# A change to a kernel

A Trainium2 kernel in raw Bass. Each change is traced through the code before it is run; then its result is given, and at the end why.

## The inputs

From the reference program:

~~~python
kernel_name = 'mk_audio_tower_d1_tok_audfeat256_r4_011a84'
~~~

The reference program's inputs, by name, type and shape:

~~~text
x: float32 [8, 375, 64]
L0_tok_l_in_w: float32 [192, 64]
L0_tok_l_in_b: float32 [192]
L0_tok_l_out_w: float32 [64, 64]
L0_tok_l_out_b: float32 [64]
L0_tok_ln1_g: float32 [64]
L0_tok_ln1_b: float32 [64]
L0_tok_ff_w1: float32 [256, 64]
L0_tok_ff_b1: float32 [256]
L0_tok_ff_w2: float32 [64, 256]
L0_tok_ff_b2: float32 [64]
L0_tok_ln2_g: float32 [64]
L0_tok_ln2_b: float32 [64]
L0_tok_m_in_w: float32 [192, 64]
L0_tok_m_in_b: float32 [192]
L0_tok_m_out_w: float32 [64, 64]
L0_tok_m_out_b: float32 [64]
L0_attn_W_Q: float32 [64, 64]
L0_attn_W_K: float32 [64, 64]
L0_attn_W_V: float32 [64, 64]
L0_ffn_Wq_pk: float32 [64, 512]
L0_ffn_pk_keys: float32 [2, 64, 8, 32]
L0_ffn_Wq: float32 [64, 512]
L0_ffn_keys_table: float32 [32768, 64]
L0_ffn_values_table: float32 [32768, 64]
L0_ffn_Wo: float32 [512, 64]
~~~

## The kernel

This version passes the check below. Parts that the changes do not touch are left out, as marked.

~~~python
from contextlib import ExitStack
import concourse.bass as bass
from concourse import mybir
import numpy as np
ALU = mybir.AluOpType
ACT = mybir.ActivationFunctionType
AX = mybir.AxisListType
F32 = mybir.dt.float32
F16 = mybir.dt.float16
BF16 = mybir.dt.bfloat16
B, L, D = 8, 375, 64
NPAIR = B // 2
KSIZE = 32
LOUT = L - KSIZE + 1
NF = L // 2 + 1
S = NF + 1
XCH = 3
XROWS = L // XCH
H = 8
DH = D // H
QT = ((0, 95), (95, 94))
EPS = 1e-5
TT = ((0, 128), (128, 128), (256, 88))
NT = len(TT)
DFF = 4 * D
NKEY = 64
TOPK = 16
DKEY = 32
NCH = NKEY * NKEY // 128
NCAND = 100
NEG = -3.0e38
FAR = -30000.0
DELTA = 5e-7
CONST = {}
# ... lines 35 to 39 left out
NCONST = _at
WT = {}
# ... lines 42 to 46 left out
NWT = _at
BIAS = {n: i for i, n in enumerate(("bq1", "bk1", "bv1", "bo1", "g1", "b1", "fb1a", "fb1b", "fb2", "g2", "b2",
                                    "bq2", "bk2", "bv2", "bo2"))}
NBIAS = len(BIAS)
def audio_tower(nc, consts, xrows, xcols, weights, biases, pkw, wq, wo, tables, out):
    with ExitStack() as ctx:
        def sb(name, shape, dt=F32):
            return ctx.enter_context(nc.sbuf_tensor(name, shape, dt))
        ps = ctx.enter_context(nc.psum_tensor("ps", [128, 8, 512], F32))
# ... lines 56 to 61 left out
        def const(name):
            return cst[:, CONST[name][0]:CONST[name][1]]
        def weight(name):
            return wts[:, WT[name][0]:WT[name][1]]
        def bias(name):
            return bia[:, BIAS[name]:BIAS[name] + 1]
# ... lines 68 to 70 left out
def token_mixer(nc, ps, hT, const, weight, bias, epst, cst, wts, bia, consts, xrows, xcols, weights, biases):
    with ExitStack() as ctx:
        def sb(name, shape, dt=F32):
            return ctx.enter_context(nc.sbuf_tensor(name, shape, dt))
        def sem(name):
            return ctx.enter_context(nc.semaphore(name))
# ... lines 77 to 81 left out
        qT = sb("qT", [128, NPAIR, S])
# ... lines 83 to 88 left out
        P = sb("P", [95, 2, 4, S])
        Z = sb("Z", [95, 2, 4])
        rz = sb("rz", [95, 2, 4])
        PT = sb("PT", [95, 2, 2, 4 * 95])
# ... lines 93 to 116 left out
        exp_done, ptr_done, pt_ready, rz_ready = sem("exp_done"), sem("ptr_done"), sem("pt_ready"), sem("rz_ready")
# ... lines 118 to 128 left out
        ahead = (score_done, on_ready, oT_ready, pt_ready, ptr_done, rz_ready, exp_done, ot_mm)
        two = [slice(0, 2), slice(2, 4)]
        def bank2(b, width=S):
            return ps[:, b, 0:2 * width].rearrange("p (a s) -> p a s", a=2)
        with nc.Block() as block:
            @block.sync
            def _(sp_):
                for count in ahead:
                    sp_.sem_inc(count, 1)
                sp_.dma_start(xr[:, :, :].rearrange("p c n -> p (c n)"), xrows.rearrange("p c b d -> p (c b d)")).then_inc(s_x, 16)
                sp_.dma_start(cst[:, :], consts).then_inc(s_const, 16)
                sp_.dma_start(xT[:, :, :], xcols).then_inc(s_x, 16)
            @block.gpsimd
            def _(pool):
                pool.wait_ge(s_x, 32)
                nc.gpsimd.tensor_copy(src[:, :, 0:1], xT[:, :, L - 1:L]).then_inc(last_done, 1)
                pool.wait_ge(k_ready, 2)
                with pool.Fori(0, NPAIR) as p:
                    pool.wait_ge(score_done, 8 * p + 1)
                    nc.gpsimd.tensor_copy(kp[:, :], kT[:, bass.ds(p, 1), :].rearrange("p a s -> p (a s)")).then_inc(kp_ready, 1)
# ... lines 149 to 338 left out
            def _(dve):
                V = nc.vector
# ... lines 341 to 369 left out
                    def normalise(t):
                        qt, b2, hf = t // 4, (t // 2) % 2, t % 2
                        n = QT[qt][1]
                        dve.wait_ge(pv_done, 8 * p + t + 1)
                        if t % 4 == 0:
                            dve.wait_ge(ot_mm, 2 * p + t // 4 + 1)
                        V.tensor_tensor(On[0:n, 64 * b2 + 32 * hf:64 * b2 + 32 * hf + 32].rearrange("p (h d) -> p h d", h=4),
                                        ps[0:n, 6 + hf, 0:32].rearrange("p (h d) -> p h d", h=4),
                                        rz[0:n, hf, :, None].to_broadcast([n, 4, DH]), ALU.mult).then_inc(on_ready, 1)
# ... lines 379 to 475 left out
def retention(nc, ps, hT, x2T, epst, const, weight):
    with ExitStack() as ctx:
        def sb(name, shape, dt=F32):
            return ctx.enter_context(nc.sbuf_tensor(name, shape, dt))
        def sem(name):
            return ctx.enter_context(nc.semaphore(name))
# ... lines 482 to 495 left out
        def flat(a):
            return a.rearrange("p a s -> p (a s)")
        with nc.Block() as block:
# ... lines 499 to 555 left out
            def _(act):
                def deviations(k):
                    for p in range(NPAIR):
                        act.wait_ge(cen_done, NPAIR * k + p + 1)
                        nc.scalar.activation(sqr[:, p, :], cen[:, p, :], ACT.Square).then_inc(sqr_done, 1)
                    for p in range(NPAIR):
                        act.wait_ge(var_mm, NPAIR * k + p + 1)
                        nc.scalar.activation(rstd[:, p, :], ps[:, 4 + p, 0:LOUT], ACT.Sqrt, bias=epst[:, :]).then_inc(std_done, 1)
                deviations(0)
                for w in range(2):
                    for p in range(NPAIR):
                        act.wait_ge(raw_mm, NPAIR * w + p + 1)
                        nc.scalar.activation(raw[:, w, p, :], ps[:, 4 * w + p, 0:LOUT], ACT.Copy).then_inc(raw_ready, 1)
                for t, (t0, n) in enumerate(TT):
                    act.wait_ge(v_mm, t + 1)
                    nc.scalar.activation(rv[0:n, t, :], ps[0:n, t, :], ACT.Copy).then_inc(v_ready, 1)
                deviations(1)
            @block.gpsimd
            def _(pool):
                for w in range(2):
                    for p in range(NPAIR):
                        pool.wait_ge(raw_ready, NPAIR * w + p + 1)
                        if w == 1:
                            pool.wait_ge(rot_ready, p + 1)
                        nc.gpsimd.tensor_tensor(rcos[:, p, :], raw[:, w, p, :], const("cos"), ALU.mult).then_inc(cos_done, 1)
            @block.vector
            def _(dve):
                V = nc.vector
                def layer_norm(k):
                    for p in range(NPAIR):
                        dve.wait_ge(mean_mm, NPAIR * k + p + 1)
                        V.tensor_tensor(cen[:, p, :], hT[:, p, :], ps[:, p, 0:LOUT], ALU.subtract).then_inc(cen_done, 1)
                    for p in range(NPAIR):
                        dve.wait_ge(std_done, NPAIR * k + p + 1)
                        V.reciprocal(rstd[:, p, :], rstd[:, p, :]).then_inc(rstd_done, 1)
                        dve.wait_ge(rstd_done, NPAIR * k + p + 1)
                        V.tensor_tensor(x2T[:, p, :], cen[:, p, :], rstd[:, p, :], ALU.mult).then_inc(ln_done, 1)
                layer_norm(0)
                for w in range(2):
                    for p in range(NPAIR):
                        dve.wait_ge(rot_mm, NPAIR * w + p + 1)
                        dve.wait_ge(cos_done, NPAIR * w + p + 1)
                        V.tensor_tensor(raw[:, w, p, :], ps[:, 4 * w + p, 0:LOUT], const("sin"), ALU.mult).then_inc(sin_done, 1)
                        dve.wait_ge(sin_done, NPAIR * w + p + 1)
                        V.tensor_tensor(rqk[:, w, p, :], raw[:, w, p, :], rcos[:, p, :], ALU.add).then_inc(rot_ready, 1)
                def decay(b):
                    for t, (t0, n) in enumerate(TT):
                        dve.wait_ge(score_mm, NT * b + t + 1)
                        if b >= 2:
                            dve.wait_ge(ret_mm, b - 1)
                        V.tensor_tensor(dec[0:n, b % 2, t, 0:LOUT - t0], ps[0:n, 3 * (b % 2) + t, 0:LOUT - t0],
                                        const("decay")[0:n, 0:LOUT - t0], ALU.mult).then_inc(dec_ready, 1)
                def add(b):
                    rows = slice(64 * (b % 2), 64 * (b % 2) + 64)
                    dve.wait_ge(ret_mm, b + 1)
                    V.tensor_tensor(hT[rows, b // 2, :], hT[rows, b // 2, :], ps[rows, 6 + b % 2, 0:LOUT], ALU.add).then_inc(ret_done, 1)
                for b in range(B):
                    decay(b)
                    if b >= 1:
                        add(b - 1)
                add(B - 1)
                layer_norm(1)
def product_key_attention(nc, ps, hT, x2T, const, pkw, wq, wo, tables, out):
    with ExitStack() as ctx:
        def sb(name, shape, dt=F32):
            return ctx.enter_context(nc.sbuf_tensor("k_" + name, shape, dt))
        def sem(name):
            return ctx.enter_context(nc.semaphore("k_" + name))
        NDC = NCH // 2
        WINDOW = (0, 2, 3, 1)
        MID0, MID1 = 6, 7
        tab = sb("tab", [128, 2, NCH, 128])
        wqh = sb("wqh", [64, 2, D])
# ... lines 629 to 636 left out
        xs = sb("xs", [64, 2, LOUT])
# ... lines 638 to 648 left out
        aS = sb("aS", [128, NT, 2, 2, 32])
        spl = sb("spl", [128, NT, 5, 2, 32], F16)
        X = sb("X", [128, 2, 4, LOUT], F16)
        E = sb("E", [128, 2, 2, LOUT])
        W = sb("W", [128, 4, 2, LOUT])
        kvs = sb("kvs", [128, LOUT])
        kv = sb("kv", [128, NT, 128])
        kT = sb("kT", [64, LOUT])
        qT = sb("qT", [64, 2, LOUT])
        P = sb("P", [128, NT, LOUT])
        nmax = sb("nmax", [128, NT])
        zz = sb("zz", [128, NT])
        rz = sb("rz", [128, NT])
        PT = sb("PT", [128, NT, LOUT])
# ... lines 663 to 667 left out
        xs_ready, sim_mm, sim_ready, top_step, thr_ready, ecs_ready, z_done, rz_z, gain_ready = (
            sem("xs_ready"), sem("sim_mm"), sem("sim_ready"), sem("top_step"), sem("thr_ready"), sem("ecs_ready"),
            sem("z_done"), sem("rz_z"), sem("gain_ready"))
        a_step, low_step, high_ready, low_ready, x_mm, x_ready = (
            sem("a_step"), sem("low_step"), sem("high_ready"), sem("low_ready"), sem("x_mm"), sem("x_ready"))
        log_mm, e_done, w_done, main_done = sem("log_mm"), sem("e_done"), sem("w_done"), sem("main_done")
        kvs_ready, kvt_mm, kv_ready, kt_mm, kT_ready, q_mm, qT_ready = (
            sem("kvs_ready"), sem("kvt_mm"), sem("kv_ready"), sem("kt_mm"), sem("kT_ready"), sem("q_mm"), sem("qT_ready"))
        s_mm, nmax_done, p_done, rz_ready, pn_ready, pt_mm, pt_ready, pt1_ready = (
            sem("s_mm"), sem("nmax_done"), sem("p_done"), sem("prz_ready"), sem("pn_ready"), sem("ppt_mm"),
            sem("ppt_ready"), sem("pt1_ready"))
        o_mm, oT_ready, y_mm, y_done = sem("o_mm"), sem("poT_ready"), sem("y_mm"), sem("y_done")
        AHEAD = {q_mm: 1, gain_ready: 1, main_done: 4, kvs_ready: 1, y_done: 1}
        def ahead(s):
            return AHEAD[s]
        def wait_alone(eng, s, value):
            eng.wait_ge(s, value)
            eng.sem_inc(passed, 1)
        def rounds(eng, body):
            with eng.Fori(0, H // 2) as hh:
                for slot in range(2):
                    body.head(hh, slot)
                    with eng.Fori(0, NPAIR) as pair:
                        for par in range(2):
                            g = hh * 8 + pair + 4 * slot
                            i = hh * 16 + pair * 2 + (8 * slot + par)
                            body.item(i, slot, par, g, pair)
        with nc.Block() as block:
            @block.sync
            def _(sync):
                def load(slot, head):
                    if isinstance(head, int):
                        t, q = tables[head], wq[:, head, :]
                        sync.dma_start(tab[:, slot, :, :], t).then_inc(s_tab[slot], 16)
                        sync.dma_start(wqh[:, slot, :], q).then_inc(s_tab[slot], 16)
                    else:
                        sync.dma_start(tab[:, slot, :, :], tables[bass.ds(head, 1)].rearrange("a p c d -> p (a c) d")).then_inc(s_tab[slot], 16)
                        sync.dma_start(wqh[:, slot, :], wq[:, bass.ds(head, 1), :].rearrange("p a d -> p (a d)")).then_inc(s_tab[slot], 16)
                for s, n in AHEAD.items():
                    sync.sem_inc(s, n)
                sync.dma_start(pkw_sb[:, :, :].rearrange("p a b -> p (a b)"), pkw).then_inc(s_load, 16)
                sync.dma_start(wos[:, :, :], wo).then_inc(s_load, 16)
                load(0, 0)
                load(1, 1)
                with sync.Fori(0, H // 2 - 1) as hh:
                    for slot in range(2):
                        wait_alone(sync, main_done, hh * (16 * NDC) + (8 * NDC * (slot + 1) + ahead(main_done)))
                        wait_alone(sync, q_mm, hh * 16 + (8 * (slot + 1) + ahead(q_mm)))
                        load(slot, hh * 2 + (slot + 2))
            @block.tensor
            def _(pe):
                mm_, tr_ = nc.tensor.matmul, nc.tensor.transpose
                eye = const("eye")
                def similarities(n, par, head):
                    pe.wait_ge(xs_ready, n + 1)
                    for t, (t0, m) in enumerate(TT):
                        rhs = (wf[:, head, :, :] if isinstance(head, int) else wf[:, bass.ds(head, 1), :, :].rearrange("p a b k -> p (a b) k"))
                        mm = mm_(ps[0:m, MID0, 128 * t:128 * t + 128], xs[:, par, t0:t0 + m], rhs, start=True, stop=True)
                    mm.then_inc(sim_mm, 1)
                def turn_scores(n, r):
                    if r == 0:
                        pe.wait_ge(low_ready, n + 1)
                    else:
                        pe.wait_ge(x_ready, 2 * n + 1)
                    bank = ps[:, MID0, :].bitcast(F16)
                    for k in range(2):
                        for t, (t0, m) in enumerate(TT):
                            mm = tr_(bank[:, LOUT * k + t0:LOUT * k + t0 + m],
                                     spl[0:m, t, 2 * r + k:2 * r + k + 2, :, :].rearrange("p b x j -> p (b x j)"), eye16[0:m, 0:m])
                    mm.then_inc(x_mm, 1)
                def log_weights(i, par, d):
                    for k in range(2):
                        c = 2 * d + k
                        mm = mm_(ps[:, 2 * (d % 2) + k, 0:LOUT], sel[:, (c // 8) % 2, c % 8, :], X[:, par, c // 8, :], start=True, stop=True)
                    mm.then_inc(log_mm, 1)
                def table_sum(i, slot, par, d):
                    for k in range(2):
                        c = 2 * d + k
                        mm = mm_(ps[:, 4 + par, 0:LOUT], tab[:, slot, 8 * WINDOW[c // 8] + c % 8, :], W[:, d % 4, k, :], start=(c == 0), stop=(c == NCH - 1))
                    mm.then_inc(main_done, 1)
                def turn_kv(i):
                    pe.wait_ge(y_done, i + ahead(y_done))
                    pe.wait_ge(kvs_ready, i + (1 + ahead(kvs_ready)))
                    for t, (t0, m) in enumerate(TT):
                        mm = tr_(ps[0:m, MID1, 128 * t:128 * t + 128], kvs[:, t0:t0 + m], eye)
                    mm.then_inc(kvt_mm, 1)
                def turn_keys(i):
                    wait_alone(pe, kv_ready, i + 1)
                    for t, (t0, m) in enumerate(TT):
                        mm = tr_(ps[0:64, MID1, t0:t0 + m], kv[0:m, t, 0:64], eye[0:m, 0:m])
                    mm.then_inc(kt_mm, 1)
                def queries(i, slot, par):
                    wait_alone(pe, kT_ready, i + 1)
                    mm_(ps[0:64, MID1, 0:LOUT], wqh[:, slot, :], xs[:, par, :], start=True, stop=True).then_inc(q_mm, 1)
                def attention_scores(i, pj, last=False):
                    if last:
                        wait_alone(pe, kT_ready, i + 1)
                    else:
                        pe.wait_ge(sim_ready, i + 2)
                        pe.wait_ge(qT_ready, i + 1)
                    for t, (t0, m) in enumerate(TT):
                        keys = t0 + m
                        bank, c0 = ((MID0, 0), (MID0, 128), (MID1, 0))[t]
                        mm_(ps[0:m, bank, c0:c0 + keys], qT[:, pj, t0:t0 + m], kT[:, 0:keys], start=True, stop=False)
                        mm = mm_(ps[0:m, bank, c0 + t0:c0 + keys], eyeb[0:m, 0:m], causb[0:m, 0:m], start=False, stop=True)
                    mm.then_inc(s_mm, 1)
                def turn_probabilities(i):
                    pe.wait_ge(pn_ready, i + 1)
                    for kt, (k0, kn) in enumerate(TT):
                        bank, c0 = ((MID1, 0), (MID0, 0), (MID1, LOUT))[kt]
                        for t, (t0, m) in enumerate(TT):
                            if t >= kt:
                                mm = tr_(ps[0:kn, bank, c0 + t0 - k0:c0 + t0 - k0 + m], P[0:m, t, k0:k0 + kn], eye[0:m, 0:m])
                    mm.then_inc(pt_mm, 1)
                def attention_output(i):
                    pe.wait_ge(pt_ready, i + 1)
                    pe.wait_ge(pt1_ready, i + 1)
                    for kt, (k0, kn) in enumerate(TT):
                        mm = mm_(ps[0:64, MID1, k0:LOUT], kv[0:kn, kt, 64:128], PT[0:kn, kt, 0:LOUT - k0], start=(kt == 0), stop=(kt == NT - 1))
                    mm.then_inc(o_mm, 1)
                def project(i, head):
                    wait_alone(pe, oT_ready, i + 1)
                    rhs = wos[:, head, :] if isinstance(head, int) else wos[:, bass.ds(head, 1), :].rearrange("p a d -> p (a d)")
                    for t, (t0, m) in enumerate(TT):
                        mm = mm_(ps[0:m, MID1, 64 * t:64 * t + 64], oT[:, t0:t0 + m], rhs, start=True, stop=True)
                    mm.then_inc(y_mm, 1)
# ... lines 794 to 806 left out
                turn_scores(0, 0)
                turn_scores(0, 1)
                pe.wait_ge(y_ready0, NT)
                pe.wait_ge(x_ready, 2)
                log_weights(0, 0, 0)
                log_weights(0, 0, 1)
                class Body:
                    @staticmethod
                    def head(hh, slot):
                        wait_alone(pe, s_tab[slot], hh * 32 + 32)
                    @staticmethod
                    def item(i, slot, par, g, pair):
                        nj = 1 - par
                        pe.wait_ge(kvs_ready, i + ahead(kvs_ready))
                        for d in range(NDC):
                            pe.wait_ge(w_done, i * NDC + (d + 1))
                            if d + 2 < NDC:
                                log_weights(i, par, d + 2)
                            else:
                                if d == NDC - 2:
                                    pe.wait_ge(x_ready, i * 2 + 3)
                                log_weights(i + 1, nj, d + 2 - NDC)
                            table_sum(i, slot, par, d)
                            if d == 0:
                                pe.wait_ge(x_ready, i * 2 + 2)
                                similarities(i + 1, nj, (g + par) // 4 if par else g // 4)
                            if d == 1:
                                turn_kv(i)
                            if d == 3:
                                turn_keys(i)
                            if d == 4:
                                queries(i, slot, par)
                            if d == 6:
                                attention_scores(i, nj)
                            if d == 9:
                                turn_probabilities(i)
                            if d == 11:
                                attention_output(i)
                                turn_scores(i + 1, 0)
                            if d == 13:
                                turn_scores(i + 1, 1)
                                project(i, g // 4 if par else ((g + 31) // 4) % 8)
                rounds(pe, Body)
                n = H * B
                turn_kv(n)
                turn_keys(n)
                attention_scores(n, 1, last=True)
                turn_probabilities(n)
                attention_output(n)
                project(n, H - 1)
            @block.scalar
            def _(act):
                A = nc.scalar.activation
                def copy_similarities(n):
                    act.wait_ge(sim_mm, n + 1)
                    A(sS[:, 0:2, :, :], ps[:, MID0, 0:256], ACT.Copy)
                    A(sS[0:88, 2, :, :], ps[0:88, MID0, 256:384], ACT.Copy).then_inc(sim_ready, 1)
                def candidate_weights(n):
                    act.wait_ge(thr_ready, n * 6 + 6)
                    A(ecs[:, :, :], rc[:, :, :], ACT.Exp)
                    A(small[:, 4, :], small[:, 3, :], ACT.Exp).then_inc(ecs_ready, 1)
                def high_part(n):
                    act.wait_ge(a_step, n * 3 + 3)
                    A(spl[:, :, 0:4, 0, :], aS[:, :, :, :, :].rearrange("p t u a j -> p t (u a) j"), ACT.Copy).then_inc(high_ready, 1)
                def copy_turned(n, par, r):
                    act.wait_ge(x_mm, n * 2 + (r + 1))
                    A(X[:, par, 2 * r:2 * r + 2, :], ps[:, MID0, :].bitcast(F16)[:, 0:2 * LOUT], ACT.Copy).then_inc(x_ready, 1)
                def exponentials(i, d):
                    act.wait_ge(log_mm, i * NDC + (d + 1))
                    A(E[:, d % 2, :, :], ps[:, 2 * (d % 2):2 * (d % 2) + 2, 0:LOUT], ACT.Exp).then_inc(e_done, 1)
                def take_sums(i, pj):
                    act.wait_ge(main_done, i * NDC + ahead(main_done))
                    A(kvs[:, :], ps[:, 4 + pj, 0:LOUT], ACT.Copy).then_inc(kvs_ready, 1)
                def scale_kv(i, pj):
                    act.wait_ge(gain_ready, i + ahead(gain_ready))
                    act.wait_ge(kvt_mm, i + 1)
                    for t, (t0, m) in enumerate(TT):
                        a = A(kv[0:m, t, :], ps[0:m, MID1, 128 * t:128 * t + 128], ACT.Copy, scale=gain[0:m, pj, t:t + 1])
                    a.then_inc(kv_ready, 1)
                def copy_keys(i):
                    act.wait_ge(kt_mm, i + 1)
                    A(kT[:, :], ps[0:64, MID1, 0:LOUT], ACT.Copy).then_inc(kT_ready, 1)
                def copy_queries(i, par):
                    act.wait_ge(q_mm, i + (1 + ahead(q_mm)))
                    A(qT[:, par, :], ps[0:64, MID1, 0:LOUT], ACT.Copy, scale=D ** -0.5).then_inc(qT_ready, 1)
                def probabilities(i):
                    act.wait_ge(nmax_done, i * 3 + 3)
                    for t, (t0, m) in enumerate(TT):
                        bank, c0 = ((MID0, 0), (MID0, 128), (MID1, 0))[t]
                        a = A(P[0:m, t, 0:t0 + m], ps[0:m, bank, c0:c0 + t0 + m], ACT.Exp, bias=nmax[0:m, t:t + 1],
                              accum_out=zz[0:m, t:t + 1])
                    a.then_inc(p_done, 1)
                def copy_turned_probabilities(i):
                    act.wait_ge(pt_mm, i + 1)
                    A(PT[:, 0, :], ps[:, MID1, 0:LOUT], ACT.Copy)
                    A(PT[0:88, 2, 0:88], ps[0:88, MID1, LOUT:LOUT + 88], ACT.Copy).then_inc(pt_ready, 1)
                def copy_output(i):
                    act.wait_ge(o_mm, i + 1)
                    A(oT[:, :], ps[0:64, MID1, 0:LOUT], ACT.Copy).then_inc(oT_ready, 1)
# ... lines 906 to 908 left out
                for t, (t0, m) in enumerate(TT):
                    act.wait_ge(y_mm0, t + 1)
                    A(y[0:m, :, t, :], ps[0:m, 2 + t, :].rearrange("p (b d) -> p b d", b=B), ACT.Copy).then_inc(y_ready0, 1)
                act.wait_ge(zeroed, 6)
                copy_similarities(0)
                candidate_weights(0)
                high_part(0)
                copy_turned(0, 0, 0)
                copy_turned(0, 0, 1)
                class Body:
                    @staticmethod
                    def head(hh, slot):
                        pass
                    @staticmethod
                    def item(i, slot, par, g, pair):
                        nj = 1 - par
                        for d in range(NDC):
                            exponentials(i, d)
                            if d == 0:
                                take_sums(i, nj)
                            if d == 1:
                                copy_similarities(i + 1)
                            if d == 2:
                                scale_kv(i, nj)
                            if d == 4:
                                copy_keys(i)
                            if d == 5:
                                copy_queries(i, par)
                            if d == 8:
                                candidate_weights(i + 1)
                                probabilities(i)
                            if d == 9:
                                high_part(i + 1)
                            if d == 10:
                                copy_turned_probabilities(i)
                            if d == 12:
                                copy_output(i)
                                copy_turned(i + 1, nj, 0)
                            if d == 14:
                                copy_turned(i + 1, nj, 1)
                rounds(act, Body)
                n = H * B
                take_sums(n, 1)
                scale_kv(n, 1)
                copy_keys(n)
                probabilities(n)
                copy_turned_probabilities(n)
                copy_output(n)
                act.wait_ge(y_done, n + 1 + ahead(y_done))
                for t, (t0, m) in enumerate(TT):
                    act.dma_start(out[:, t0:t0 + m, :].rearrange("b t d -> t b d"), y[0:m, :, t, :]).then_inc(s_out, 16)
                act.wait_ge(s_out, 16 * NT)
            @block.gpsimd
            def _(pool):
                G = nc.gpsimd
                def centre_scores(n):
                    pool.wait_ge(thr_ready, n * 6 + 6)
                    for a in range(2):
                        G.tensor_tensor(aS[:, :, :, a, :], sS[:, :, a, :].rearrange("p t (u j) -> p t u j", u=2),
                                        off[:, :, a, None, None].to_broadcast([128, NT, 2, 32]), ALU.subtract).then_inc(a_step, 1)
                    wait_alone(pool, a_step, n * 3 + 2)
                    G.tensor_scalar(aS[:, :, :, :, :], aS[:, :, :, :, :], -NEG, FAR, ALU.min, ALU.max).then_inc(a_step, 1)
                    pool.wait_ge(high_ready, n + 1)
                    G.tensor_tensor(spl[:, :, 0:4, 1, :], aS[:, :, :, :, :].rearrange("p t u a j -> p t (u a) j"),
                                    spl[:, :, 0:4, 0, :], ALU.subtract).then_inc(low_step, 1)
                    wait_alone(pool, low_step, n + 1)
                    G.tensor_copy(spl[:, :, 4, :, :], spl[:, :, 0, :, :]).then_inc(low_ready, 1)
                def normalise(i):
                    wait_alone(pool, rz_ready, i + 1)
                    for t, (t0, m) in enumerate(TT):
                        a = G.tensor_scalar(P[0:m, t, 0:t0 + m], P[0:m, t, 0:t0 + m], rz[0:m, t:t + 1], None, ALU.mult)
                    a.then_inc(pn_ready, 1)
                pool.wait_ge(zeroed, 6)
                centre_scores(0)
                class Body:
                    @staticmethod
                    def head(hh, slot):
                        pass
                    @staticmethod
                    def item(i, slot, par, g, pair):
                        normalise(i)
                        centre_scores(i + 1)
                rounds(pool, Body)
                normalise(H * B)
            @block.vector
            def _(dve):
                V = nc.vector
                MX, AM, LOW, DT, EDT = 0, 1, 2, 3, 4
                def take_tokens(par, pair):
                    s = x2T[64 * par:64 * par + 64, pair, :] if isinstance(pair, int) else \
                        x2T[64 * par:64 * par + 64, bass.ds(pair, 1), :].rearrange("p a s -> p (a s)")
                    V.tensor_copy(xs[:, par, :], s).then_inc(xs_ready, 1)
                STEPS = 6 + 6 + 6 + 2 + 3 + 3 + 3
# ... lines 1002 to 1026 left out
                def sums_drop(n):
                    wait_alone(dve, top_step, n * STEPS + 23)
                    for t in range(NT):
                        V.match_replace(rc[:, t, :], fin[:, t, 0:8], cand[:, t, :], NEG).then_inc(top_step, 1)
                def threshold(n):
                    dve.wait_ge(top_step, n * STEPS + STEPS)
                    mx = fin[:, :, 0]
                    V.tensor_reduce(small[:, AM, :], top[:, :, :, :].rearrange("p t a k -> p t (a k)"), AX.X, ALU.max,
                                    apply_absolute_value=True).then_inc(thr_ready, 1)
                    V.tensor_tensor(rc[:, :, :], cand[:, :, :], fin[:, :, 0:1].to_broadcast([128, NT, NCAND]), ALU.subtract).then_inc(thr_ready, 1)
                    dve.wait_ge(thr_ready, n * 6 + 1)
                    V.scalar_tensor_tensor(small[:, LOW, :], small[:, AM, :], -DELTA, fin[:, :, 15], ALU.mult, ALU.add).then_inc(thr_ready, 1)
                    dve.wait_ge(thr_ready, n * 6 + 3)
                    V.scalar_tensor_tensor(small[:, MX, :], mx, -80.0, small[:, LOW, :], ALU.add, ALU.max).then_inc(thr_ready, 1)
                    dve.wait_ge(thr_ready, n * 6 + 4)
                    V.tensor_tensor(small[:, DT, :], small[:, MX, :], mx, ALU.subtract)
                    V.tensor_copy(off[:, :, 1], top[:, :, 1, 0]).then_inc(thr_ready, 1)
                    V.tensor_tensor(off[:, :, 0], small[:, MX, :], top[:, :, 1, 0], ALU.subtract).then_inc(thr_ready, 1)
                def softmax_sum(n):
                    dve.wait_ge(ecs_ready, n + 1)
                    for t in range(NT):
                        V.scalar_tensor_tensor(ecs[:, t, :], cand[:, t, :], small[:, MX, t:t + 1], ecs[:, t, :], ALU.is_ge, ALU.mult,
                                               accum_out=zs[:, t:t + 1]).then_inc(z_done, 1)
                def token_gain(n, par):
                    dve.wait_ge(z_done, n * 3 + 3)
                    V.reciprocal(zs[:, :], zs[:, :]).then_inc(rz_z, 1)
                    dve.wait_ge(rz_z, n + 1)
                    V.tensor_tensor(gain[:, par, :], small[:, EDT, :], zs[:, :], ALU.mult).then_inc(gain_ready, 1)
                def weights(i, d):
                    dve.wait_ge(main_done, i * NDC + (d - 3 + ahead(main_done)))
                    dve.wait_ge(e_done, i * NDC + (d + 1))
                    V.scalar_tensor_tensor(W[:, d % 4, :, :], ps[:, 2 * (d % 2):2 * (d % 2) + 2, 0:LOUT], 0.0, E[:, d % 2, :, :],
                                           ALU.is_ge, ALU.mult).then_inc(w_done, 1)
                def row_max(i):
                    dve.wait_ge(s_mm, i + 1)
                    for t, (t0, m) in enumerate(TT):
                        bank, c0 = ((MID0, 0), (MID0, 128), (MID1, 0))[t]
                        V.tensor_reduce(nmax[0:m, t:t + 1], ps[0:m, bank, c0:c0 + t0 + m], AX.X, ALU.max, negate=True).then_inc(nmax_done, 1)
                def row_sum(i):
                    dve.wait_ge(p_done, i + 1)
                    V.reciprocal(rz[:, :], zz[:, :]).then_inc(rz_ready, 1)
                def copy_turned_probabilities(i):
                    dve.wait_ge(pt_mm, i + 1)
                    V.tensor_copy(PT[:, 1, 0:216], ps[:, MID0, 0:216]).then_inc(pt1_ready, 1)
                def add_output(i, b):
                    dve.wait_ge(y_mm, i + 1)
                    if isinstance(b, int):
                        full, part = y[:, b, 0:2, :], y[0:88, b, 2, :]
                    else:
                        full = y[:, bass.ds(b, 1), 0:2, :].rearrange("p a t d -> p (a t) d")
                        part = y[0:88, bass.ds(b, 1), 2, :].rearrange("p a d -> p (a d)")
                    V.tensor_tensor(full, full, ps[:, MID1, 0:128].rearrange("p (t d) -> p t d", t=2), ALU.add)
                    V.tensor_tensor(part, part, ps[0:88, MID1, 128:192], ALU.add).then_inc(y_done, 1)
                def cast(o, name):
                    V.tensor_copy(o, const(name)).then_inc(cast_done, 1)
                cast(sel[:, :, :, :].rearrange("p w c m -> p (w c m)"), "sel")
# ... lines 1083 to 1105 left out
                class Body:
                    @staticmethod
                    def head(hh, slot):
                        pass
                    @staticmethod
                    def item(i, slot, par, g, pair):
                        nj = 1 - par
                        for d in range(NDC):
                            weights(i, d)
                            if d == 2:
                                halves_max(i + 1, False)
                            if d == 3:
                                halves_drop(i + 1)
                            if d == 4:
                                halves_max(i + 1, True)
                            if d == 5:
                                candidates(i + 1)
                                sums_max(i + 1, False)
                            if d == 6:
                                sums_drop(i + 1)
                                sums_max(i + 1, True)
                            if d == 7:
                                threshold(i + 1)
                            if d == 8:
                                row_max(i)
                            if d == 9:
                                row_sum(i)
                            if d == 10:
                                copy_turned_probabilities(i)
                            if d == 11:
                                softmax_sum(i + 1)
                            if d == 12:
                                token_gain(i + 1, nj)
                                dve.wait_ge(q_mm, i + 1 + ahead(q_mm))
                                take_tokens(par, (pair + 1) % 4)
                            if d == 14:
                                add_output(i, pair * 2 if par else ((pair + 3) % 4) * 2 + 1)
                rounds(dve, Body)
                n = H * B
                row_max(n)
                row_sum(n)
                copy_turned_probabilities(n)
                add_output(n, B - 1)
def _constants():
    c = np.zeros((128, NCONST), np.float32)
    def put(name, a):
        lo, hi = CONST[name]
        a = np.asarray(a, np.float64 if a.dtype == np.float64 else np.float32)
        c[:a.shape[0], lo:hi] = a.reshape(a.shape[0], -1)
# ... lines 1155 to 1173 left out
    put("cos", np.tile(np.cos(angles), (2, 1)))
    put("sin", np.tile(np.sin(angles), (2, 1)))
# ... lines 1176 to 1187 left out
def _pair(w):
    z = np.zeros((128, 128), w.dtype)
    z[:64, :64] = w
    z[64:, 64:] = w
    return z
def _twice(w):
    return np.concatenate([w, w], 0)
# ... lines 1195 to 1226 left out
def kernel(**inputs):
# ... lines 1228 to 1231 left out
    for name, a in _arrays(inputs).items():
        arrays[f"in_{name}"] = a
        args[name] = nc.dram_tensor(f"in_{name}", a.shape, mybir.dt.from_np(a.dtype), kind="ExternalInput").ap()
    args["out"] = nc.dram_tensor("out_0", (B, LOUT, D), F32, kind="ExternalOutput").ap()
# ... lines 1236 to 1239 left out
~~~

## The check

Each version is built for the chip and then run in the instruction-level simulator with its race detector on. The run must end, and the outputs must be finite and agree with the reference within bounds. A version can fail by a data race, a semaphore race, a deadlock, NaN or inf, wrong values, a read of memory that it has not written, or a refusal by the build. The simulator fills memory that was never written with NaN and refuses most reads of bytes that still belong to an earlier tile. The race detector takes semaphore waits and drains, with what follows from them, as order. Queue order serves between TensorE's matmuls and transposes, except in the row-tile case below; on another engine it does not order a compute instruction's write after an earlier compute instruction's read, whatever the distance. It also counts as data races, when nothing orders them, two engines on one PSUM bank and 32-partition quadrant, reads included; two matmuls from different row tiles of one tiling mode into one bank and quadrant; and two Pool instructions in which different Q7 cores both read or both write the same 16 partitions, the cores being counted from each operand's start partition. A wait on an engine's compute instruction covers its earlier compute instructions. Most reads of SBUF or PSUM bytes last written under another tensor's name are refused, padding included.

## Change 1, to the kernel above

~~~diff
--- before.py
+++ after.py
@@ -649,7 +649,6 @@
         aS = sb("aS", [128, NT, 2, 2, 32])
         spl = sb("spl", [128, NT, 5, 2, 32], F16)
         X = sb("X", [128, 2, 4, LOUT], F16)
-        E = sb("E", [128, 2, 2, LOUT])
         W = sb("W", [128, 4, 2, LOUT])
         kvs = sb("kvs", [128, LOUT])
         kv = sb("kv", [128, NT, 128])
@@ -683,6 +682,8 @@
         def wait_alone(eng, s, value):
             eng.wait_ge(s, value)
             eng.sem_inc(passed, 1)
+        def score_area(t, pj):
+            return ((4 + pj, 0), (4 + pj, 128), (MID1, 0))[t]
         def rounds(eng, body):
             with eng.Fori(0, H // 2) as hh:
                 for slot in range(2):
@@ -719,7 +720,7 @@
                 mm_, tr_ = nc.tensor.matmul, nc.tensor.transpose
                 eye = const("eye")
                 def similarities(n, par, head):
-                    pe.wait_ge(xs_ready, n + 1)
+                    wait_alone(pe, xs_ready, n + 1)
                     for t, (t0, m) in enumerate(TT):
                         rhs = (wf[:, head, :, :] if isinstance(head, int) else wf[:, bass.ds(head, 1), :, :].rearrange("p a b k -> p (a b) k"))
                         mm = mm_(ps[0:m, MID0, 128 * t:128 * t + 128], xs[:, par, t0:t0 + m], rhs, start=True, stop=True)
@@ -756,25 +757,22 @@
                     for t, (t0, m) in enumerate(TT):
                         mm = tr_(ps[0:64, MID1, t0:t0 + m], kv[0:m, t, 0:64], eye[0:m, 0:m])
                     mm.then_inc(kt_mm, 1)
-                def queries(i, slot, par):
+                def queries(i, slot, par, pj):
+                    mm_(ps[0:64, 4 + pj, 0:LOUT], wqh[:, slot, :], xs[:, par, :], start=True, stop=True).then_inc(q_mm, 1)
+                def attention_scores(i, pj, last=False):
+                    if not last:
+                        pe.wait_ge(qT_ready, i + 1)
                     wait_alone(pe, kT_ready, i + 1)
-                    mm_(ps[0:64, MID1, 0:LOUT], wqh[:, slot, :], xs[:, par, :], start=True, stop=True).then_inc(q_mm, 1)
-                def attention_scores(i, pj, last=False):
-                    if last:
-                        wait_alone(pe, kT_ready, i + 1)
-                    else:
-                        pe.wait_ge(sim_ready, i + 2)
-                        pe.wait_ge(qT_ready, i + 1)
                     for t, (t0, m) in enumerate(TT):
                         keys = t0 + m
-                        bank, c0 = ((MID0, 0), (MID0, 128), (MID1, 0))[t]
+                        bank, c0 = score_area(t, pj)
                         mm_(ps[0:m, bank, c0:c0 + keys], qT[:, pj, t0:t0 + m], kT[:, 0:keys], start=True, stop=False)
                         mm = mm_(ps[0:m, bank, c0 + t0:c0 + keys], eyeb[0:m, 0:m], causb[0:m, 0:m], start=False, stop=True)
                     mm.then_inc(s_mm, 1)
-                def turn_probabilities(i):
-                    pe.wait_ge(pn_ready, i + 1)
+                def turn_probabilities(i, pj):
+                    pe.wait_ge(p_done, i + 1)
                     for kt, (k0, kn) in enumerate(TT):
-                        bank, c0 = ((MID1, 0), (MID0, 0), (MID1, LOUT))[kt]
+                        bank, c0 = ((MID1, 0), (4 + pj, 0), (MID1, LOUT))[kt]
                         for t, (t0, m) in enumerate(TT):
                             if t >= kt:
                                 mm = tr_(ps[0:kn, bank, c0 + t0 - k0:c0 + t0 - k0 + m], P[0:m, t, k0:k0 + kn], eye[0:m, 0:m])
@@ -807,9 +805,12 @@
                 turn_scores(0, 0)
                 turn_scores(0, 1)
                 pe.wait_ge(y_ready0, NT)
-                pe.wait_ge(x_ready, 2)
                 log_weights(0, 0, 0)
                 log_weights(0, 0, 1)
+                pe.wait_ge(e_done, 1)
+                log_weights(0, 0, 2)
+                pe.wait_ge(x_ready, 2)
+                similarities(1, 1, 0)
                 class Body:
                     @staticmethod
                     def head(hh, slot):
@@ -817,41 +818,41 @@
                     @staticmethod
                     def item(i, slot, par, g, pair):
                         nj = 1 - par
-                        pe.wait_ge(kvs_ready, i + ahead(kvs_ready))
                         for d in range(NDC):
+                            pe.wait_ge(e_done, i * NDC + (d + 2))
+                            if d + 3 < NDC:
+                                log_weights(i, par, d + 3)
+                            else:
+                                if d == NDC - 3:
+                                    pe.wait_ge(x_ready, i * 2 + 3)
+                                log_weights(i + 1, nj, d + 3 - NDC)
                             pe.wait_ge(w_done, i * NDC + (d + 1))
-                            if d + 2 < NDC:
-                                log_weights(i, par, d + 2)
-                            else:
-                                if d == NDC - 2:
-                                    pe.wait_ge(x_ready, i * 2 + 3)
-                                log_weights(i + 1, nj, d + 2 - NDC)
                             table_sum(i, slot, par, d)
-                            if d == 0:
-                                pe.wait_ge(x_ready, i * 2 + 2)
-                                similarities(i + 1, nj, (g + par) // 4 if par else g // 4)
                             if d == 1:
                                 turn_kv(i)
+                            if d == 2:
+                                queries(i, slot, par, nj)
                             if d == 3:
                                 turn_keys(i)
-                            if d == 4:
-                                queries(i, slot, par)
-                            if d == 6:
+                            if d == 5:
                                 attention_scores(i, nj)
-                            if d == 9:
-                                turn_probabilities(i)
-                            if d == 11:
+                            if d == 8:
+                                turn_probabilities(i, nj)
+                            if d == 10:
                                 attention_output(i)
                                 turn_scores(i + 1, 0)
-                            if d == 13:
+                            if d == 12:
                                 turn_scores(i + 1, 1)
                                 project(i, g // 4 if par else ((g + 31) // 4) % 8)
+                            if d == 14:
+                                pe.wait_ge(x_ready, i * 2 + 4)
+                                similarities(i + 2, par, (g + 1) // 4)
                 rounds(pe, Body)
                 n = H * B
                 turn_kv(n)
                 turn_keys(n)
                 attention_scores(n, 1, last=True)
-                turn_probabilities(n)
+                turn_probabilities(n, 1)
                 attention_output(n)
                 project(n, H - 1)
             @block.scalar
@@ -872,8 +873,9 @@
                     act.wait_ge(x_mm, n * 2 + (r + 1))
                     A(X[:, par, 2 * r:2 * r + 2, :], ps[:, MID0, :].bitcast(F16)[:, 0:2 * LOUT], ACT.Copy).then_inc(x_ready, 1)
                 def exponentials(i, d):
+                    act.wait_ge(main_done, i * NDC + (d - 3 + ahead(main_done)))
                     act.wait_ge(log_mm, i * NDC + (d + 1))
-                    A(E[:, d % 2, :, :], ps[:, 2 * (d % 2):2 * (d % 2) + 2, 0:LOUT], ACT.Exp).then_inc(e_done, 1)
+                    A(W[:, d % 4, :, :], ps[:, 2 * (d % 2):2 * (d % 2) + 2, 0:LOUT], ACT.Exp).then_inc(e_done, 1)
                 def take_sums(i, pj):
                     act.wait_ge(main_done, i * NDC + ahead(main_done))
                     A(kvs[:, :], ps[:, 4 + pj, 0:LOUT], ACT.Copy).then_inc(kvs_ready, 1)
@@ -886,13 +888,13 @@
                 def copy_keys(i):
                     act.wait_ge(kt_mm, i + 1)
                     A(kT[:, :], ps[0:64, MID1, 0:LOUT], ACT.Copy).then_inc(kT_ready, 1)
-                def copy_queries(i, par):
+                def copy_queries(i, par, pj):
                     act.wait_ge(q_mm, i + (1 + ahead(q_mm)))
-                    A(qT[:, par, :], ps[0:64, MID1, 0:LOUT], ACT.Copy, scale=D ** -0.5).then_inc(qT_ready, 1)
-                def probabilities(i):
+                    A(qT[:, par, :], ps[0:64, 4 + pj, 0:LOUT], ACT.Copy, scale=D ** -0.5).then_inc(qT_ready, 1)
+                def probabilities(i, pj):
                     act.wait_ge(nmax_done, i * 3 + 3)
                     for t, (t0, m) in enumerate(TT):
-                        bank, c0 = ((MID0, 0), (MID0, 128), (MID1, 0))[t]
+                        bank, c0 = score_area(t, pj)
                         a = A(P[0:m, t, 0:t0 + m], ps[0:m, bank, c0:c0 + t0 + m], ACT.Exp, bias=nmax[0:m, t:t + 1],
                               accum_out=zz[0:m, t:t + 1])
                     a.then_inc(p_done, 1)
@@ -914,7 +916,6 @@
                 candidate_weights(0)
                 high_part(0)
                 copy_turned(0, 0, 0)
-                copy_turned(0, 0, 1)
                 class Body:
                     @staticmethod
                     def head(hh, slot):
@@ -925,33 +926,34 @@
                         for d in range(NDC):
                             exponentials(i, d)
                             if d == 0:
+                                copy_turned(i, par, 1)
+                            if d == 2:
+                                copy_similarities(i + 1)
+                            if d == 3:
                                 take_sums(i, nj)
-                            if d == 1:
-                                copy_similarities(i + 1)
-                            if d == 2:
+                            if d == 5:
                                 scale_kv(i, nj)
-                            if d == 4:
+                            if d == 6:
+                                copy_queries(i, par, nj)
+                            if d == 7:
                                 copy_keys(i)
-                            if d == 5:
-                                copy_queries(i, par)
-                            if d == 8:
+                            if d == 10:
+                                probabilities(i, nj)
                                 candidate_weights(i + 1)
-                                probabilities(i)
-                            if d == 9:
+                            if d == 11:
                                 high_part(i + 1)
-                            if d == 10:
+                            if d == 12:
                                 copy_turned_probabilities(i)
-                            if d == 12:
+                            if d == 14:
                                 copy_output(i)
                                 copy_turned(i + 1, nj, 0)
-                            if d == 14:
-                                copy_turned(i + 1, nj, 1)
                 rounds(act, Body)
                 n = H * B
+                copy_turned(n, 0, 1)
                 take_sums(n, 1)
                 scale_kv(n, 1)
                 copy_keys(n)
-                probabilities(n)
+                probabilities(n, 1)
                 copy_turned_probabilities(n)
                 copy_output(n)
                 act.wait_ge(y_done, n + 1 + ahead(y_done))
@@ -973,11 +975,6 @@
                                     spl[:, :, 0:4, 0, :], ALU.subtract).then_inc(low_step, 1)
                     wait_alone(pool, low_step, n + 1)
                     G.tensor_copy(spl[:, :, 4, :, :], spl[:, :, 0, :, :]).then_inc(low_ready, 1)
-                def normalise(i):
-                    wait_alone(pool, rz_ready, i + 1)
-                    for t, (t0, m) in enumerate(TT):
-                        a = G.tensor_scalar(P[0:m, t, 0:t0 + m], P[0:m, t, 0:t0 + m], rz[0:m, t:t + 1], None, ALU.mult)
-                    a.then_inc(pn_ready, 1)
                 pool.wait_ge(zeroed, 6)
                 centre_scores(0)
                 class Body:
@@ -986,10 +983,8 @@
                         pass
                     @staticmethod
                     def item(i, slot, par, g, pair):
-                        normalise(i)
                         centre_scores(i + 1)
                 rounds(pool, Body)
-                normalise(H * B)
             @block.vector
             def _(dve):
                 V = nc.vector
@@ -1053,30 +1048,26 @@
                     dve.wait_ge(rz_z, n + 1)
                     V.tensor_tensor(gain[:, par, :], small[:, EDT, :], zs[:, :], ALU.mult).then_inc(gain_ready, 1)
                 def weights(i, d):
-                    dve.wait_ge(main_done, i * NDC + (d - 3 + ahead(main_done)))
                     dve.wait_ge(e_done, i * NDC + (d + 1))
-                    V.scalar_tensor_tensor(W[:, d % 4, :, :], ps[:, 2 * (d % 2):2 * (d % 2) + 2, 0:LOUT], 0.0, E[:, d % 2, :, :],
+                    V.scalar_tensor_tensor(W[:, d % 4, :, :], W[:, d % 4, :, :], 1.0, W[:, d % 4, :, :],
                                            ALU.is_ge, ALU.mult).then_inc(w_done, 1)
-                def row_max(i):
+                def row_max(i, pj):
                     dve.wait_ge(s_mm, i + 1)
                     for t, (t0, m) in enumerate(TT):
-                        bank, c0 = ((MID0, 0), (MID0, 128), (MID1, 0))[t]
+                        bank, c0 = score_area(t, pj)
                         V.tensor_reduce(nmax[0:m, t:t + 1], ps[0:m, bank, c0:c0 + t0 + m], AX.X, ALU.max, negate=True).then_inc(nmax_done, 1)
                 def row_sum(i):
                     dve.wait_ge(p_done, i + 1)
                     V.reciprocal(rz[:, :], zz[:, :]).then_inc(rz_ready, 1)
-                def copy_turned_probabilities(i):
+                def copy_turned_probabilities(i, pj):
                     dve.wait_ge(pt_mm, i + 1)
-                    V.tensor_copy(PT[:, 1, 0:216], ps[:, MID0, 0:216]).then_inc(pt1_ready, 1)
+                    V.tensor_copy(PT[:, 1, 0:216], ps[:, 4 + pj, 0:216]).then_inc(pt1_ready, 1)
                 def add_output(i, b):
                     dve.wait_ge(y_mm, i + 1)
-                    if isinstance(b, int):
-                        full, part = y[:, b, 0:2, :], y[0:88, b, 2, :]
-                    else:
-                        full = y[:, bass.ds(b, 1), 0:2, :].rearrange("p a t d -> p (a t) d")
-                        part = y[0:88, bass.ds(b, 1), 2, :].rearrange("p a d -> p (a d)")
-                    V.tensor_tensor(full, full, ps[:, MID1, 0:128].rearrange("p (t d) -> p t d", t=2), ALU.add)
-                    V.tensor_tensor(part, part, ps[0:88, MID1, 128:192], ALU.add).then_inc(y_done, 1)
+                    for t, (t0, m) in enumerate(TT):
+                        o = y[0:m, b, t, :] if isinstance(b, int) else y[0:m, bass.ds(b, 1), t, :].rearrange("p a d -> p (a d)")
+                        a = V.scalar_tensor_tensor(o, ps[0:m, MID1, 64 * t:64 * t + 64], rz[0:m, t:t + 1], o, ALU.mult, ALU.add)
+                    a.then_inc(y_done, 1)
                 def cast(o, name):
                     V.tensor_copy(o, const(name)).then_inc(cast_done, 1)
                 cast(sel[:, :, :, :].rearrange("p w c m -> p (w c m)"), "sel")
@@ -1127,24 +1118,25 @@
                             if d == 7:
                                 threshold(i + 1)
                             if d == 8:
-                                row_max(i)
+                                row_max(i, nj)
                             if d == 9:
-                                row_sum(i)
-                            if d == 10:
-                                copy_turned_probabilities(i)
-                            if d == 11:
-                                softmax_sum(i + 1)
-                            if d == 12:
-                                token_gain(i + 1, nj)
                                 dve.wait_ge(q_mm, i + 1 + ahead(q_mm))
                                 take_tokens(par, (pair + 1) % 4)
-                            if d == 14:
+                            if d == 10:
+                                row_sum(i)
+                            if d == 11:
+                                copy_turned_probabilities(i, nj)
+                            if d == 12:
+                                softmax_sum(i + 1)
+                            if d == 13:
+                                token_gain(i + 1, nj)
+                            if d == 15:
                                 add_output(i, pair * 2 if par else ((pair + 3) % 4) * 2 + 1)
                 rounds(dve, Body)
                 n = H * B
-                row_max(n)
+                row_max(n, 1)
                 row_sum(n)
-                copy_turned_probabilities(n)
+                copy_turned_probabilities(n, 1)
                 add_output(n, B - 1)
 def _constants():
     c = np.zeros((128, NCONST), np.float32)
~~~

### Trace

**Step 1. The hunks in order.**
- `E` goes; `score_area(t, pj)` places scores in banks 4+pj (columns 0 and 128) and MID1.
- `similarities` uses `wait_alone` on `xs_ready`.
- `queries` moves from MID1 to bank 4+pj and drops its `kT_ready` wait. `attention_scores` drops `sim_ready` and takes `kT_ready`. `turn_probabilities` waits on `p_done` and uses bank 4+pj for kt=1.
- PE prologue: a third `log_weights` after `e_done` 1, then `similarities(1, 1, 0)`.
- PE item: the `kvs_ready` wait goes, `log_weights` runs three ahead behind a new `e_done` wait, stages move, and `similarities(i + 2, ...)` comes at d=14.
- ACT: `exponentials` writes W behind `main_done`; stages move; `copy_turned(.., 1)` goes to d=0 of the next item, with a tail call.
- Pool: `normalise` goes.
- DVE: `weights` in place on W, `add_output` scales by `rz`, stages move.

**Step 2. W in place.** NCH is 64·64/128 = 32, so NDC is 16. `exponentials(i, d)` waits for `main_done` at 16i + d + 1, of which 4 are granted ahead, so 16i + d − 3 table sums are complete: the last reader of slot d%4 is `table_sum` d−4. DVE waits for `e_done` 16i+d+1 before rewriting the slot, and PE waits for `w_done` before reading it. The test `exp >= 1.0` stands for `log >= 0`. The order closes on those three waits.

**Step 3. Log banks.** Log d uses banks 2(d%2) and the next one. Log d+3 shares a pair with d+1, whose only reader is now `exponentials(i, d+1)`. That is increment 16i+d+2 of `e_done`, exactly the new wait. In the prologue, log 2 reuses banks 0 and 1 after `e_done` 1. Bank order holds.

**Step 4. Is bank 4+pj free for each user?** In item i the table sums go to bank 4+par, everything else to 4+nj. `queries(i)` follows `turn_kv(i)`, whose `kvs_ready` wait for i+2 covers `take_sums(i)`. The scores follow `qT_ready` i+1, the turned probabilities follow `p_done`, and the DVE read gives `pt1_ready`, for which `attention_output(i)` waits. `table_sum(i+1, 0)` is later on PE, so the removed item-head wait is not missed.

**Step 5. MID0 and MID1.** `similarities(i + 2)` waits for `x_ready` 2i+4, which is `copy_turned(i+1, r=1)`, the last MID0 read. MID1 passes through `kv_ready`, `kT_ready`, `p_done`, `pt_ready`, `oT_ready` and `y_done`, each waited by PE. `halves_max`, left out, presumably carries the `sim_ready` wait; no fault is drawn from it.

**Step 6. Deferred normalisation.** `add_output` multiplies rows of tokens by `rz[0:m, t:t + 1]`, the same per-row factor as before. It has one PSUM input and one SBUF tensor, legal on VectorE. The Trainium skill warns that a same-engine read after write needs a semaphore. Here `row_sum` precedes the `pt1_ready` instruction on DVE, PE waits for `pt1_ready`, and `y_mm` returns to DVE, so that order is carried.

**Step 7. Progress through a middle item.** At d=1 `turn_kv` needs `take_sums` behind exponential 3; log 3 was issued at d=0. At d=3 `turn_keys` needs `scale_kv` behind exponential 5; log 5 was issued at d=2. At d=5 the scores need `copy_keys` behind exponential 7; log 7 was issued at d=4. At d=8 `p_done` needs exponential 10, with log 10 issued at d=7. At d=10 `pt_ready` needs exponential 12, log 12 issued at d=9. At d=12 `x_ready` 2i+3 needs exponential 14, log 14 issued at d=11. Each feeder precedes its wait, so the middle trips move.

**Step 8. The item boundary.** At d=14 PE waits for `x_ready` 2i+4, raised by ACT in item i+1 after `exponentials(i+1, 0)`. Its log was issued at d=13 and its `main_done` value needs table sum (i, 12), already issued. At d=15 PE waits for `e_done` 16i+17, which is the same exponential (i+1, 0). Both clear while an item i+1 exists.

**Step 9. The last item, i = 63.** `rounds` has 4·2·4·2 = 64 items, i from 0 to 63. For d=14, `x_ready` must reach 130: 1 in the prologue, 64 at d=0, 64 at d=14 and the tail `copy_turned(n, 0, 1)` make 130. The tail call comes before anything else in ACT's tail and waits for `x_mm` 130, which `turn_scores(64, 1)` supplies at d=12. `xs_ready` must be 66: two prologue takes (needed already by item 1) plus 64 give that, the prologue lines being left out. So d=14 passes.

For d=15 the line `pe.wait_ge(e_done, i * NDC + (d + 2))` asks for 63·16 + 17 = 1025. Who supplies the 1025th? The only printed increment is in `exponentials`, called 16 times in each of 64 items: 1024. The ACT tail calls `copy_turned`, `take_sums`, `scale_kv` and so on, but no `exponentials(64, 0)`. `AHEAD` lists `q_mm, gain_ready, main_done, kvs_ready, y_done`, not `e_done`. A hidden extra increment would have let the old `weights` wait, `e_done >= 16i+d+1`, pass one exponential too early, so none is to be expected there.

**Step 10. Does anything release PE?** PE stands before `table_sum(63, 15)`. ACT, after the tail `copy_turned`, reaches `take_sums(64)`, which needs `main_done` 64·16 + 4 = 1028. Available are 4 + 1023 = 1027. ACT therefore waits for PE, and PE for an exponential ACT never issues. DVE finishes weights (63, 15) and `add_output(63)`, then waits in `row_max(64)` for `s_mm` 65, which PE cannot reach. No engine can proceed.

**Step 11. Other places.** `wf` is indexed up to (31+1)//4 = 8, as the old call at i=63 already did, so the range does not grow. The removed `rz_ready` and `pn_ready` waits go together with Pool's `normalise`, and no printed wait on either remains. `take_tokens` at d=9 still waits for `queries(i)` through `q_mm`. `P` is rewritten by ACT only after its own `pt_mm` wait for the previous item.

**Step 12. Weighing.** No unordered access was found; banks 4 and 5 close through `kvs_ready`, `qT_ready`, `p_done` and `pt1_ready`. The decisive fault is the count at the last trip: 1025 asked of `e_done`, 1024 supplied, on every schedule. The forecast is that the run stops with PE, ACT and DVE waiting at the end of the last head.

Verdict before the run: it deadlocks (chance of passing: 4 in 100).

### Result

The version deadlocked.

~~~text
DeadlockException: Deadlock detected!
simulate(): machine quiescent with 26 timeline(s) still parked — deadlock:
  core 0 I-2594: parked on SemWait { wait: SyncWait { sync_type: semaphore, id: 206, ant_name: Some("k_e_done"), wait_mode: sem_ge_reg, wait_value: None, wait_reg: Some("PE_tmp_2591") }, receive_overhead_ns: 29 }
  core 0 I-3235: parked on SemWait { wait: SyncWait { sync_type: semaphore, id: 208, ant_name: Some("k_main_done"), wait_mode: sem_ge_imm, wait_value: Some(1028), wait_reg: None }, receive_overhead_ns: 8 }
  core 0 I-4313: parked on SemWait { wait: SyncWait { sync_type: semaphore, id: 216, ant_name: Some("k_s_mm"), wait_mode: sem_ge_imm, wait_value: Some(65), wait_reg: None }, receive_overhead_ns: 7 }
[cut]
~~~

## Trying a fix

Step 9 found this: `k_e_done` parks PE with its register value not printed, 1025 by the trace. Step 10 explains ACT at `k_main_done` 1028 and DVE at `k_s_mm` 65. The ACT tail must supply `exponentials(64, 0)`; granting `e_done` ahead would weaken its other waits.

~~~diff
--- before.py
+++ after.py
@@ -950,4 +950,5 @@
                 rounds(act, Body)
                 n = H * B
+                exponentials(n, 0)
                 copy_turned(n, 0, 1)
                 take_sums(n, 1)
~~~

The added call needs `log_mm` 1025, reached at d=13 of item 63, and `main_done` 1025, reached after table sum (63, 12), the last reader of W slot 0. Both precede PE's waits at d=14 and d=15. It raises `e_done` to 1025 after reading banks 0 and 1, which log (64, 2) then overwrites. Nothing reads the extra W. The tail counts close; a race hidden by the deadlock is the remaining risk. Chance of passing: 84 in 100.

The patched version passed the check.

The run confirms that the tail lacked one exponential: with `exponentials(n, 0)` the items and the tail pass the check. The patched version was not run on a chip. It cures the fault, and PE's three-ahead order stays whole. It adds only one activation to the tail, whose W slot no later sum reads. The printed lines show no other count to mend. No hunk of the change was tested alone.

## Why change 1 failed

The rule is counting in the code: a wait for more than the total of all increments never ends. Before the change PE ran two logs ahead behind `w_done` 16i + d + 1, at most 1024, which the items themselves supplied. A chip would hang too (not run), as the Trainium skill's page on hangs lists unsatisfiable semaphore waits as a cause.

The trace in hindsight. Steps 9 and 10 decided it, and the message bears them out. Recounted, `x_ready` 130 and `x_mm` 130 agree, and so does the item boundary in step 8.

Step 5 guessed at the `sim_ready` wait in `halves_max`. Step 9 took the two prologue `take_tokens` from left-out lines, and inferred that no hidden `e_done` increment exists. The deadlock settles that inference, and PE standing at `e_done` shows that it got past the `xs_ready` wait of d = 14. The pass of the patched version supports the bank and W orders of steps 2 to 6 under the checker.

To carry over. When a software pipeline is deepened so that one engine waits on the next item's stage, evaluate that wait at the last trip and count the producer's increments, its tail included.
